# A change to a kernel

A Trainium2 kernel in raw Bass for eight cores. Each change is traced through the code before it is run; then its result is given, and at the end why.

## The inputs

From the reference program:

~~~python
kernel_name = 'mk_conv_seq_d1_conv_nchw256_4ce75c'
_drawn_inputs = setup_inputs
def setup_inputs(seed: int = 0):
    np.random.seed(seed)
    _w = jnp.asarray
    def _rec_inputs():
        import jax
        import jax.numpy as jnp
        _gk = jax.random.key(seed)
        x = -0.0002928 + 1 * jax.random.normal(jax.random.fold_in(_gk, 1), (4, 256, 64, 64), jnp.float32)
        return x
    x = _rec_inputs()
    def _L0_conv_setup():
        import jax, jax.numpy as jnp
        import numpy as np
        EPS = 1e-05
        key = jax.random.key(seed)
        ks = jax.random.split(key, 6)
        B, C, H, W = (4, 256, 64, 64)
        Cr = C // 4
        return {'x': jax.random.normal(ks[0], (B, C, H, W), dtype=jnp.float32), 'gamma': jax.random.normal(ks[1], (1,), dtype=jnp.float32), 'w1': jax.random.normal(ks[2], (Cr, C), dtype=jnp.float32) * 0.05, 'b1': jax.random.normal(ks[3], (Cr,), dtype=jnp.float32) * 0.05, 'w2': jax.random.normal(ks[4], (C, Cr), dtype=jnp.float32) * 0.05, 'b2': jax.random.normal(ks[5], (C,), dtype=jnp.float32) * 0.05}
    _L0_conv_all = _L0_conv_setup()
    _L0_conv_in = {k: v for k, v in _L0_conv_all.items() if k in ('gamma', 'w1', 'b1', 'w2', 'b2', )}
    del _L0_conv_all
    return {
        "x": x,
        "L0_conv_gamma": _L0_conv_in["gamma"],
        "L0_conv_w1": _L0_conv_in["w1"],
        "L0_conv_b1": _L0_conv_in["b1"],
        "L0_conv_w2": _L0_conv_in["w2"],
        "L0_conv_b2": _L0_conv_in["b2"],
    }
def setup_inputs(seed=0):
    import zlib
    import numpy as np
    out = dict(_drawn_inputs(seed))
    spreads = {}
    factors = {'L0_conv_w1': 3.122}
    for name, (base, spread) in spreads.items():
        noise = np.random.default_rng([zlib.crc32(name.encode()), seed]).standard_normal(out[name].shape)
        drawn = base * np.exp(spread * noise) if base else spread * noise
        out[name] = jnp.asarray(drawn.astype(out[name].dtype))
    for name, factor in factors.items():
        out[name] = (out[name] * factor).astype(out[name].dtype)
    return out
~~~

## The kernel

This version passes the check below. Parts that the changes do not touch are left out, as marked.

~~~python
import math
from collections import namedtuple
from contextlib import ExitStack
import numpy as np
import concourse.bass as bass
from concourse import mybir
F32 = mybir.dt.float32
F16 = mybir.dt.float16
I32 = mybir.dt.int32
ALU = mybir.AluOpType
ACT = mybir.ActivationFunctionType
AX = mybir.AxisListType
CORES = 8
P = 128
# ... lines 15 to 26 stand in the diff
PAIR_TILES = 2
def block_order(NB):
    QB = NB // 2
    columns = [b for i in range(QB) for b in (i, QB + i)]
    return [columns[1], columns[0]] + columns[2:]
def tile_order(NB, NT, CH, slots):
    QB, QT = NB // 2, NT // 2
    tiles, accs = [], []
    v = o = 0
# ... lines 36 to 47 stand in the diff
        v += pv
        o += other
    def turn(b):
        for k in range(CH):
            add("turn", b, None, k)
    prepared = block_order(NB)
    turn(prepared[0])
    turn(prepared[1])
    for g in range((NT - QT) // GROUP):
        for q, blk in enumerate(b for i in range(QB) for b in (i, QB + i)):
            if g == 0 and 1 <= q and q + 1 < NB:
                turn(prepared[q + 1])
            inside = [c for c in range((blk - QB) * TPB, (blk - QB + 1) * TPB) if c >= 0]
            for t in range(GROUP):
                taken = tuple((c, unit[c, g]) for c in inside if c < g * GROUP)
                later = sorted({c // PAIR_TILES for c in inside if c >= (g + 1) * GROUP})
                kept = list(zip(later, sorted(free.pop() for _ in later)))
                unit.update({(g * GROUP + t, pair): slot for pair, slot in kept})
                add("other", QT + g * GROUP + t, blk, t, blk < QB, t == 0, t == GROUP - 1, kept=tuple(kept), taken=taken)
            if blk < QB:
                accs.append(blk)
            for c in inside:
                if c < g * GROUP:
# ... lines 71 to 76 left out
    for p in range(len(pairs) + 1):
        if p < len(pairs):
            i, j = pairs[p]
            for t in range(TPB):
                add("direct", i * TPB + t, j, t, True, t == 0, t == TPB - 1, pair=p)
            accs.append(j)
        if p >= 1:
            i, j = pairs[p - 1]
# ... lines 85 to 91 stand in the diff
        accs.append(i)
    return tiles, accs
def attention_gate_kernel(nc, xt, xq, gamma, w1t, b1, w2t, b2, out):
    NB, _, _, C = xt.shape
    N = NB * BLK
    NT = N // P
    QB, QT = NB // 2, NT // 2
    NQ = N // 2
    R = w1t.shape[1]
    CH = C // P
    assert CH == 2 and NB == 8 and GROUP == 2
    KEEP_SLOTS = 32
    KEEP_COLS = PAIR_TILES * P
    tiles, accs = tile_order(NB, NT, CH, KEEP_SLOTS)
    prepared = block_order(NB)
    place = {b: idx for idx, b in enumerate(prepared)}
    TILES = len(tiles)
    by_v = [tile for tile in tiles if tile.v is not None]
    turns = [tile for tile in tiles if tile.kind == "turn"]
    others = [tile for tile in tiles if tile.o is not None]
    ends = {tile.k: tile for tile in by_v if tile.last}
    keeping = {tile.k: n for n, tile in enumerate(tile for tile in tiles if tile.kept)}
    OTHERS = len(others)
    PER_GROUP = GROUP * NB
    GROUPS = OTHERS // PER_GROUP
    OWN0 = TILES - QB * TPB
    OWN_ACC0 = len(accs) - QB
    PAIR0 = others[-1].k + 1
    PAIRS = (OWN0 - PAIR0) // (2 * TPB)
# ... lines 121 to 127 stand in the diff
        def sb(name, shape, dt):
            return ctx.enter_context(nc.sbuf_tensor(name, shape, dt))
        def sem(name):
            return ctx.enter_context(nc.semaphore(name))
        xh = sb("xh", [P, CH, N], F16)
        xl = sb("xl", [P, CH, N], F16)
        xTh = sb("xTh", [P, NT, C], F16)
        xTl = sb("xTl", [P, NT, C], F16)
        store = sb("store", [P, EXP_SLOTS, BLK], F32)
        x_in = store[:, 0:NB * TPB * C // BLK, :].rearrange("p s n -> p (s n)").rearrange("p (i t c) -> p i t c", i=NB, t=TPB)
        y = store[:, 0:QB * CH, :].rearrange("p (j k) n -> p j k n", j=QB)
        wh = store[:, QB * CH:QB * CH + N // (2 * BLK), :].rearrange("p s n -> p (s n)").bitcast(F16)
# ... lines 140 to 146 stand in the diff
        xTn = keep[:, 0:TURN_SLOTS * TPB * C // KEEP_COLS, :].rearrange("p s n -> p (s n)").rearrange(
            "p (u t c) -> p u t c", u=TURN_SLOTS, t=TPB)
        s_mem = keep[:, 0:2 * TPB * BLK // KEEP_COLS, :].rearrange("p s n -> p (s n)").rearrange(
            "p (u t n) -> p u t n", u=2, t=TPB)
        t_ring = sb("t_ring", [P, EXPONENTS, BLK], F32)
        e_ring = sb("e_ring", [P, RING, BLK], F32)
        eh_ring = sb("eh_ring", [P, RING, BLK], F16)
        el_ring = sb("el_ring", [P, RING, BLK], F16)
        s_wide = eh_ring[:].rearrange("p i (t j) -> p i t j", t=TPB)
        searched = e_ring[:, 0:TPB * C // BLK, :].rearrange("p s n -> p (s n)").rearrange("p (t c) -> p t c", t=TPB)
        identf = sb("identf", [P, P], F32)
# ... lines 158 to 164 stand in the diff
        half = sb("half", [P, NT], F32)
        r0 = sb("r0", [P, NT], F32)
        r1 = sb("r1", [P, NT], F32)
        r2 = sb("r2", [P, NT], F32)
        r3 = sb("r3", [P, NT], F32)
        rs = sb("rs", [P, NT], F32)
        offset = sb("offset", [P, 2 * TPB], F32)
        d1 = sb("d1", [P, NT], F32)
        scol = sb("scol", [P, NT], F32)
        nbias = sb("nbias", [P, NT], F32)
        vmin = sb("vmin", [P, 1], F32)
        low = sb("low", [1, 1], F32)
        flag = sb("flag", [1, 1], I32)
        smax = sb("smax", [P, NB], F32)
        srow = sb("srow", [P, NT], F32)
# ... lines 180 to 185 stand in the diff
        w_pair = sb("w_pair", [P, NT, 2], F16)
        x_row = sb("x_row", [1, CH, C], F32)
        xsum = sb("xsum", [P, CH], F32)
        osum = sb("osum", [P, CH], F32)
# ... lines 190 to 192 left out
        pool_in = sb("pool_in", [P, CH], F32)
        w1T = sb("w1T", [P, CH, R], F32)
        w2T = sb("w2T", [R, C], F32)
        b1c = sb("b1c", [R, 1], F32)
        b2c = sb("b2c", [P, CH], F32)
        nb2 = sb("nb2", [P, CH], F32)
        gam = sb("gam", [P, 1], F32)
        hid = sb("hid", [R, 1], F32)
        ez = sb("ez", [P, CH], F32)
        ez1 = sb("ez1", [P, CH], F32)
# ... lines 203 to 214 stand in the diff
        x_ld = [sem(f"x_ld{i}") for i in range(NB)]
        par_in = sem("par_in")
        consts = sem("consts")
        par_done = sem("par_done")
# ... lines 219 to 228 left out
        xsum_done = sem("xsum_done")
# ... lines 230 to 247 left out
        s_ready = sem("s_ready")
        row_exp = sem("row_exp")
        sub_done = sem("sub_done")
        copy_done = sem("copy_done")
# ... lines 252 to 265 stand in the diff
        rchain = sem("rchain")
        wh_cast = sem("wh_cast")
        wl_cast = sem("wl_cast")
        wcol_ps = sem("wcol_ps")
        wh_done = sem("wh_done")
        wp_done = sem("wp_done")
# ... lines 272 to 280 left out
        y_pool = sem("y_pool")
        gated = sem("gated")
        y_out = sem("y_out")
# ... lines 284 to 292 stand in the diff
            eng.sem_inc(passed, 1)
        def copies_by(tile):
            if tile.pair is not None:
                return len(keeping) + tile.pair * TPB + tile.t + 1
            return len(keeping) + PAIRS * TPB + tile.blk * (TPB - 1) + min(tile.t + 1, TPB - 1)
        def cols(blk):
            return slice(blk * BLK, (blk + 1) * BLK)
        @block.sync
        def _(sp):
            for i, b in enumerate(prepared):
                sp.dma_start(x_in[:, i], xt[b]).then_inc(x_ld[i], 16)
            sp.dma_start(w1T[:], w1t.rearrange("(k p) r -> p k r", p=P)).then_inc(par_in, 16)
            sp.dma_start(w2T[:], w2t).then_inc(par_in, 16)
            sp.dma_start(b1c[:], b1.rearrange("(r a) -> r a", a=1)).then_inc(par_in, 16)
# ... lines 307 to 321 left out
        @block.gpsimd
        def _(pool):
            nc.gpsimd.memset(identf[:], 0.0).then_inc(consts, 1)
# ... lines 325 to 331 stand in the diff
            def power(n):
                pool.wait_ge(ve_done, n + 1)
                s = slice(2 * n * TPB, 2 * (n + 1) * TPB)
                nc.gpsimd.tensor_tensor(r0[:, s], ve[:, s], half[:, s], ALU.pow).then_inc(pow_done, 1)
            def low_transposed(i):
                wait_apart(pool, (xTh_done, i + 1))
# ... lines 338 to 352 stand in the diff
            power(2)
            power(3)
            low_transposed(1)
# ... lines 356 to 365 stand in the diff
                nc.gpsimd.tensor_tensor(y[:, QB - 1, k, :], y[:, QB - 1, k, :], weight[:, cols(k)], ALU.add
                                        ).then_inc(y_pool, 1)
        @block.scalar
        def _(act):
            act.wait_ge(consts, 6)
            nc.scalar.copy(identh[:], identf[:]).then_inc(par_done, 1)
            def normalise(i):
                act.wait_ge(rs_done, 1)
                for t in range(TPB):
                    n = i * TPB + t
                    last = nc.scalar.activation(xTn[:, i, t, :], x_in[:, i, t, :], ACT.Identity, bias=offset[:, n:n + 1],
                                                scale=rs[:, n:n + 1])
                last.then_inc(norm_act, 1)
            def high_transposed(i):
                act.wait_ge(*normalised(i))
                n = prepared[i] * TPB
                nc.scalar.copy(xTh[:, n:n + TPB, :], xTn[:, i % TURN_SLOTS]).then_inc(xTh_done, 1)
            def high(tile):
                act.wait_ge(s_ready, tile.k + 1)
                nc.scalar.copy(xh[:, tile.t, cols(tile.row)], ps[:, tile.bank, :]).then_inc(xh_done, 1)
            def shifts(i):
                act.wait_ge(turned_ps, i + 1)
                nc.scalar.copy(shift[:, cols(i)], ps[:, ACC + i, :]).then_inc(shift_done, 1)
            for i in range(2):
                normalise(i)
            for tile in tiles[:TURNED]:
# ... lines 392 to 396 left out
            nc.scalar.mul(nb2[:], b2c[:], -1.0).then_inc(par_done, 1)
            act.wait_ge(xs_ps, 1)
            nc.scalar.copy(x_row[:], ps[0:1, SUM_BANK, :].rearrange("p (t c) -> p t c", t=CH)).then_inc(xrow_done, 1)
# ... lines 400 to 402 left out
            def keep_rows(tile):
                if tile.o == PER_GROUP:
                    act.wait_ge(xTl_done, NB)
# ... lines 406 to 412 left out
                to = keep[:, slot:slot + step * (n - 1) + 1:step, :]
                frm = ps[:, tile.bank, a:a + n * KEEP_COLS].rearrange("p (s n) -> p s n", s=n)
                nc.scalar.copy(to, frm).then_inc(copy_done, 1)
            def row_exps(tile):
                g = tile.o // PER_GROUP
                act.wait_ge(s_ready, tile.k + 1)
                if tile.v is not None:
                    act.wait_ge(sub_done, tile.v + 1)
                if tile.o >= EXP_SLOTS:
                    act.wait_ge(w_done, tile.o - EXP_SLOTS + 1)
                elif tile.o < PER_GROUP:
                    act.wait_ge(*normalised(tile.o // 2))
                if g >= 2 and tile.o % PER_GROUP == 0:
                    act.wait_ge(zrow_done, g - 1)
                n = column(tile.row)
                nc.scalar.activation(store[:, tile.o % EXP_SLOTS, :], ps[:, tile.bank, :], ACT.Exp,
                                     bias=nbias[:, n:n + 1], scale=float(2.0 ** (-2 * XS)),
                                     accum_out=z_part[:, g % 2, tile.t, tile.blk:tile.blk + 1]).then_inc(row_exp, 1)
            def keep_scores(tile):
                act.wait_ge(s_ready, tile.k + 1)
                act.wait_ge(sub_done, tile.v + 1)
                if tile.pair is not None:
                    nc.scalar.copy(s_mem[:, tile.pair % 2, tile.t, :], ps[:, tile.bank, :]).then_inc(copy_done, 1)
                elif tile.t < TPB - 1:
                    later = slice((tile.t + 1) * P, BLK)
                    nc.scalar.copy(s_mem[:, tile.blk % 2, tile.t, later], ps[:, tile.bank, later]).then_inc(copy_done, 1)
            def exps(v):
                act.wait_ge(sub_done, v + 1)
                if v >= RING:
# ... lines 442 to 449 stand in the diff
                nc.scalar.copy(wh[:, cols(j)], weight[:, cols(j)]).then_inc(wh_cast, 1)
            for tile in tiles[TURNED:]:
                if tile.kind == "turn":
                    high(tile)
                    if tile.t == CH - 1 and place[tile.row] + 1 < NB:
                        high_transposed(place[tile.row] + 1)
                if tile.kind == "direct":
                    keep_scores(tile)
                if tile.v is not None:
                    exps(tile.v)
# ... lines 460 to 476 stand in the diff
            for k in range(CH):
                nc.scalar.activation(weight[:, cols(k)], cacc[:, k, cols(QB - 1)], ACT.Copy, scale=gcw[:, k:k + 1]
                                     ).then_inc(gated, 1)
        @block.vector
        def _(dve):
# ... lines 482 to 496 left out
            def guarded(n):
                dve.wait_ge(ag_done, 2 * (n + 1))
                s = slice(2 * n * TPB, 2 * (n + 1) * TPB)
                nc.vector.tensor_scalar(ve[:, s], mv[:, s, 1], EPS, None, ALU.add).then_inc(ve_done, 1)
            def inverse_roots(i, j):
                s = slice(i * TPB, j * TPB)
                dve.wait_ge(pow_done, j // 2)
                dve.wait_ge(ve_done, j // 2)
                chained(nc.vector.tensor_tensor(r1[:, s], r0[:, s], r0[:, s], ALU.mult))
                chained(nc.vector.tensor_tensor(r2[:, s], r1[:, s], ve[:, s], ALU.mult))
                chained(nc.vector.tensor_scalar(r3[:, s], r2[:, s], -0.5 * 2 ** XS, 1.5 * 2 ** XS, ALU.mult, ALU.add))
                chained(nc.vector.tensor_tensor(rs[:, s], r3[:, s], r0[:, s], ALU.mult))
            def tokens(to, i):
                for t in range(TPB):
                    n = i * TPB + t
                    last = nc.vector.tensor_scalar(to[:, t, :], x_in[:, i, t, :], mv[:, n, 0:1], rs[:, n:n + 1],
                                                   ALU.subtract, ALU.mult)
# ... lines 514 to 520 left out
            def low_channels(tile):
                dve.wait_ge(xh_done, place[tile.row] * CH + tile.t + 1)
                nc.vector.tensor_tensor(xl[:, tile.t, cols(tile.row)], ps[:, tile.bank, :], xh[:, tile.t, cols(tile.row)],
                                        ALU.subtract).then_inc(xl_done, 1)
            dve.wait_ge(consts, 6)
# ... lines 526 to 543 left out
            nc.vector.tensor_reduce(vmin[:], mv[:, :, 1], AX.X, ALU.min).then_inc(vmin_done, 1)
            for tile in tiles[:TURNED]:
                low_channels(tile)
            dve.wait_ge(ve_done, NB // 2)
# ... lines 548 to 551 left out
            nc.vector.tensor_reduce(low[:], ps[0:1, MIN_BANK, 0:P], AX.X, ALU.min).then_inc(fchain, 1)
# ... lines 553 to 560 left out
            with dve.If_ne(search, 0):
                dve.wait_ge(dchain, count[0])
                for i in range(NB):
# ... lines 564 to 567 left out
                    nc.vector.tensor_copy(xh[:, :, cols(prepared[i])], ps[:, ACC:ACC + CH, :]).then_inc(mx_xh, 1)
                for r in range(NT):
# ... lines 570 to 575 left out
                    nc.vector.tensor_reduce(srow[:, n:n + 1], smax[:], AX.X, ALU.max).then_inc(mx_chain, 1)
# ... lines 577 to 579 left out
                nc.vector.tensor_scalar(scol[:], srow[:], 2.0 ** (-2 * XS), -ES * math.log(2.0), ALU.mult, ALU.add
                                        ).then_inc(mx_chain, 1)
                dve.wait_ge(mx_chain, NT + 2)
# ... lines 583 to 587 left out
            def sub(tile):
                dve.wait_ge(s_ready, tile.k + 1)
                if tile.o is not None and tile.o < PER_GROUP and tile.t == 0:
                    dve.wait_ge(shift_done, tile.blk + 1)
                if tile.v >= EXPONENTS:
                    dve.wait_ge(e_done, tile.v - EXPONENTS + 1)
                nc.vector.scalar_tensor_tensor(t_ring[:, tile.v % EXPONENTS, :], ps[:, tile.bank, :], float(2.0 ** (-2 * XS)),
                                               shift[:, cols(tile.blk)], ALU.mult, ALU.subtract).then_inc(sub_done, 1)
            def low_part(v):
                dve.wait_ge(e_done, v + 1)
                if v >= RING:
                    dve.wait_ge(pv_done, v - RING + 1)
                nc.vector.tensor_tensor(el_ring[:, v % RING, :], e_ring[:, v % RING, :], eh_ring[:, v % RING, :],
                                        ALU.subtract).then_inc(el_done, 1)
            def add_context(tile):
                n, bank = tile.acc, acc_bank(tile.acc)
                dve.wait_ge(pv_done, tile.v + 1)
                to = cacc[:, :, cols(tile.blk)]
                if n < QB:
                    nc.vector.tensor_copy(to, ps[:, bank:bank + CH, :]).then_inc(acc_done, 1)
                else:
                    dve.wait_ge(acc_done, n)
                    nc.vector.tensor_tensor(to, to, ps[:, bank:bank + CH, :], ALU.add).then_inc(acc_done, 1)
            def row_sums(g):
                dve.wait_ge(row_exp, (g + 1) * PER_GROUP)
                nc.vector.tensor_reduce(z_row[:, g % 2, :], z_part[:, g % 2], AX.X, ALU.add).then_inc(zrow_done, 1)
                dve.wait_ge(zrow_done, g + 1)
                nc.vector.reciprocal(rz_row[:, g % 2, :], z_row[:, g % 2, :]).then_inc(rzrow_done, 1)
                dve.wait_ge(rzrow_done, g + 1)
            def add_weight(tile):
                g = tile.o // PER_GROUP
                to = weight[:, cols(tile.blk)]
# ... lines 620 to 622 left out
                if g == 0 and tile.t == 0:
                    nc.vector.tensor_scalar(to, frm, rz_row[:, 0, 0:1], None, ALU.mult).then_inc(w_done, 1)
                else:
# ... lines 626 to 637 stand in the diff
                nc.vector.tensor_copy(rz_wide[:].rearrange("p a t j -> p (a t) j"),
                                      rz_pair[:].rearrange("p a t -> p (a t)").unsqueeze(2).broadcast_to([P, 2 * TPB, P])
                                      ).then_inc(rz_done, 1)
            def normalise_context(i):
                dve.wait_ge(zb_done, i + 1)
# ... lines 643 to 649 stand in the diff
                nc.vector.tensor_tensor(wl[:, cols(j)], weight[:, cols(j)], wh[:, cols(j)], ALU.subtract).then_inc(wl_cast, 1)
            waiting = None
            for k in range(TURNED, TILES + LAG + 2):
                tile = tiles[k] if k < TILES else None
                if tile is not None and tile.v is not None:
# ... lines 655 to 661 stand in the diff
                    low_channels(tile)
                    continue
                before = tiles[k - 2] if k < TILES else None
                if before is not None and before.kind == "turn" and before.t == CH - 1 and 2 <= place[before.row] < NB - 2:
                    normalise(place[before.row] + 2)
                w = k - PAIR0 + OTHERS if tile is None or tile.o is None else tile.o
                if 0 <= w - W_LAG < OTHERS:
# ... lines 669 to 695 stand in the diff
            nc.vector.tensor_reduce(ctot[:], csum[:], AX.X, ALU.add).then_inc(gchain, 1)
            dve.wait_ge(gchain, 3)
            nc.vector.tensor_tensor(pool_in[:], ctot[:], base[:], ALU.add).then_inc(pin_done, 1)
            dve.wait_ge(ez_done, CH)
            nc.vector.tensor_scalar(ez1[:], ez[:], 1.0, None, ALU.add).then_inc(gchain, 1)
            dve.wait_ge(gchain, 4)
            nc.vector.reciprocal(cw[:], ez1[:]).then_inc(gchain, 1)
            dve.wait_ge(gchain, 5)
            dve.wait_ge(par_in, 16 * 5)
            nc.vector.tensor_scalar(gcw[:], cw[:], gam[:], None, ALU.mult).then_inc(gchain, 1)
            dve.wait_ge(gchain, 6)
            for j in range(QB - 1):
                dve.wait_ge(y_ld[j], 16)
                for k in range(CH):
                    nc.vector.scalar_tensor_tensor(y[:, j, k, :], cacc[:, k, cols(j)], gcw[:, k:k + 1], y[:, j, k, :],
                                                   ALU.mult, ALU.add).then_inc(y_done, 1)
        @block.tensor
        def _(pe):
            def sums_x(i):
                pe.wait_ge(x_ld[i], 16)
                for t in range(0, TPB, CH):
                    last = nc.tensor.matmul(ps[0:1, SUM_BANK, :], ones[:], x_in[:, i, t:t + CH, :].rearrange("p t c -> p (t c)"),
                                            start=(i == 0 and t == 0), stop=(i == NB - 1 and t == TPB - CH))
                return last
            def turned_shifts(i):
                pe.wait_ge(wide_done, i + 1)
                for t in range(TPB):
                    last = nc.tensor.matmul(ps[:, ACC + i, t * P:(t + 1) * P], s_wide[:, i, t, :], identh[:],
                                            start=True, stop=True)
                last.then_inc(turned_ps, 1)
            def free_bank(tile):
                before = tile.before
                if before is None:
# ... lines 729 to 733 left out
                if before.kept:
                    pe.wait_ge(copy_done, keeping[before.k] + 1)
                if before.kind == "direct":
                    pe.wait_ge(copy_done, copies_by(before))
                if before.v is not None:
                    pe.wait_ge(sub_done, before.v + 1)
            def turned(tile):
                free_bank(tile)
                pe.wait_ge(*normalised(place[tile.row]))
                for t in range(TPB):
                    last = nc.tensor.transpose(ps[:, tile.bank, t * P:(t + 1) * P],
                                               xTn[:, place[tile.row] % TURN_SLOTS, t, tile.t * P:(tile.t + 1) * P], identf[:])
                last.then_inc(s_ready, 1)
            def scores(tile):
                free_bank(tile)
                if tile.o is not None and tile.o < PER_GROUP and tile.t == 0:
                    pe.wait_ge(xl_done, CH * max(2, place[tile.blk] + 1))
                m, slot = tile.row * P, tile.bank
                if tile.kind == "other":
                    kept = [keep[:, unit, :] for _, unit in tile.taken]
                    copies = sum(1 for at in keeping if at < tile.k - tile.o % PER_GROUP)
                else:
                    kept = [s_mem[:, tile.blk % 2, u, :] for u in range(tile.t if tile.pair is None else 0)]
                    copies = copies_by(tile) - (tile.t < TPB - 1)
                new = len(kept) * P
                if new < BLK:
                    n = tile.blk * BLK + new
                    for k in range(CH):
                        for a, c in ((xh, xh), (xh, xl), (xl, xh)):
                            last = nc.tensor.matmul(ps[:, slot, new:], a[:, k, m:m + P], c[:, k, n:n + BLK - new],
                                                    start=(k == 0 and a is xh and c is xh), stop=(k == CH - 1 and a is xl))
                if kept:
                    pe.wait_ge(copy_done, copies)
                for i, scored in enumerate(kept):
                    last = nc.tensor.transpose(ps[:, slot, i * P:(i + 1) * P], scored[:, tile.t * P:(tile.t + 1) * P], identf[:])
                last.then_inc(s_ready, 1)
            def flipped(tile):
                free_bank(tile)
                pe.wait_ge(copy_done, len(keeping) + (tile.pair + 1) * TPB)
                for i in range(TPB):
                    last = nc.tensor.transpose(ps[:, tile.bank, i * P:(i + 1) * P],
                                               s_mem[:, tile.pair % 2, i, tile.t * P:(tile.t + 1) * P], identf[:])
# ... lines 776 to 784 stand in the diff
                if tile.o == 2 * PER_GROUP:
                    pe.wait_ge(xTl_done, NB)
                for k in range(CH):
                    for a, c in ((xTh, eh_ring), (xTl, eh_ring), (xTh, el_ring)):
# ... lines 789 to 836 stand in the diff
            for i in range(4):
                sums_x(i)
            for tile in tiles[:TURNED]:
                turned(tile)
            for i in range(4, NB):
# ... lines 842 to 848 left out
            with pe.If_ne(search, 0):
                pe.wait_ge(xrow_done, 1)
                for i in range(NB):
# ... lines 852 to 854 left out
                    for k in range(CH):
                        for t in range(TPB):
                            last = nc.tensor.transpose(ps[:, ACC + k, t * P:(t + 1) * P], searched[:, t, k * P:(k + 1) * P],
                                                       identf[:])
                    last.then_inc(mx_turn, 1)
                pe.wait_ge(mx_xh, NB)
                for r in range(NT):
                    for u in range(2):
                        if r or u:
                            pe.wait_ge(mx_done, 2 * r + u)
                        for j in range(QB):
                            for k in range(CH):
                                last = nc.tensor.matmul(ps[:, ACC + j, :], xh[:, k, r * P:(r + 1) * P],
                                                        xh[:, k, cols(u * QB + j)], start=(k == 0), stop=(k == CH - 1))
                        last.then_inc(mx_s, 1)
            for k in range(TURNED, TILES + LAG):
                if k < TILES:
                    if tiles[k].kind == "turn":
                        turned(tiles[k])
                    elif tiles[k].kind == "flip":
                        flipped(tiles[k])
                    else:
                        scores(tiles[k])
                if k == TURNED + GROUP - 1:
                    pe.wait_ge(par_done, 1)
                    pe.wait_ge(xrow_done, 1)
# ... lines 881 to 908 stand in the diff
    import concourse.bacc as bacc
    from concourse.bass_utils import run_bass_kernel_spmd
    x = np.asarray(x)
    B, C, H, W = x.shape
    N = H * W
    NB, QB, CH = N // BLK, N // BLK // 2, C // P
# ... lines 915 to 922 left out
    for core in range(CORES):
        b, h = divmod(core, CORES // B)
        tokens = np.roll(x[b].reshape(C, N), -h * (N // 2), axis=1)
        xt = np.ascontiguousarray(tokens.reshape(C, NB, TPB, P).transpose(1, 3, 2, 0))
        xq = np.ascontiguousarray(tokens[:, :N // 2].reshape(CH, P, QB, BLK).transpose(2, 1, 0, 3))
        in_maps.append({"xt": xt, "xq": xq, **same})
    nc = bacc.Bacc("TRN2", target_bir_lowering=False, num_devices=1)
    args = [nc.dram_tensor(name, a.shape, mybir.dt.from_np(a.dtype), kind="ExternalInput").ap()
            for name, a in in_maps[0].items()]
# ... lines 932 to 934 left out
    halves = [np.asarray(r["out"]).transpose(2, 1, 0, 3).reshape(C, N // 2) for r in res]
    per = CORES // B
    return np.stack([np.concatenate(halves[b * per:(b + 1) * per], axis=1) for b in range(B)]).reshape(B, C, H, W)
~~~

## The check

Each version is built for the chip and then run in the instruction-level simulator with its race detector on. The run must end, and the outputs must be finite and agree with the reference within bounds. A version can fail by a data race, a semaphore race, a deadlock, NaN or inf, wrong values, a read of memory that it has not written, or a refusal by the build. The simulator fills memory that was never written with NaN and refuses most reads of bytes that still belong to an earlier tile.

## Change 1, to the kernel above

~~~diff
--- before.py
+++ after.py
@@ -15,12 +15,14 @@
 BLK = 512
 TPB = BLK // P
 RING = 4
+BANKS = 3
 EXPONENTS = 2
 LAG = 4
 EPS = 1e-5
 XS = 6
 ES = 13
 ZS = ES + 12
+Z_DOWN = 12
 VAR_SAFE = 1e-3
 Tile = namedtuple("Tile", "k kind row blk t v acc first last o kept taken pair bank before")
 GROUP = 2
@@ -36,12 +38,11 @@
     free = list(range(slots))
     unit = {}
     holds = {}
-    own0 = None
     def add(kind, row, blk, t, pv=False, first=False, last=False, kept=(), taken=(), pair=None):
         nonlocal v, o
         other = kind == "other"
         k = len(tiles)
-        bank = k % RING if own0 is None else (k - own0) % (RING - 1)
+        bank = k % BANKS
         tiles.append(Tile(k, kind, row, blk, t, v if pv else None, len(accs) if pv else None, first, last,
                           o if other else None, kept, taken, pair, bank, holds.get(bank)))
         holds[bank] = tiles[-1]
@@ -85,7 +86,6 @@
             for t in range(TPB):
                 add("flip", j * TPB + t, i, t, True, t == 0, t == TPB - 1, pair=p - 1)
             accs.append(i)
-    own0 = len(tiles)
     for i in range(QB):
         for t in range(TPB):
             add("direct", i * TPB + t, i, t, True, t == 0, t == TPB - 1)
@@ -121,7 +121,13 @@
     TURNED = 2 * CH
     EXP_SLOTS = PER_GROUP + 2
     W_LAG = PER_GROUP + 1
-    pool_low = [tile.v for tile in by_v if tile.o is not None and tile.o >= 2 * PER_GROUP and tile.t == GROUP - 1]
+    CAST0 = PAIR0 + W_LAG + 1
+    W_AT = CAST0 + NB + 3
+    O_AT = W_AT + 3
+    HT = NT // 2
+    by_blk = {b: [tile.v for tile in by_v if tile.blk == b] for b in range(QB)}
+    PARTS = len(by_blk[0])
+    z_col = {v: b * PARTS * TPB + n * TPB for b, vs in by_blk.items() for n, v in enumerate(vs)}
     def column(row):
         return place[row // TPB] * TPB + row % TPB
     with ExitStack() as ctx:
@@ -140,7 +146,6 @@
         wl = store[:, QB * CH + N // (2 * BLK):QB * CH + N // BLK, :].rearrange("p s n -> p (s n)").bitcast(F16)
         cacc = sb("cacc", [P, CH, NQ], F32)
         weight = sb("weight", [P, N], F32)
-        zsum = sb("zsum", [P, NQ], F32)
         shift = sb("shift", [P, NQ], F16)
         TURN_SLOTS = 3
         keep = sb("keep", [P, KEEP_SLOTS, KEEP_COLS], F32)
@@ -158,7 +163,7 @@
         identh = sb("identh", [P, P], F16)
         ones = sb("ones", [P, 1], F32)
         ones16 = sb("ones16", [P, 1], F16)
-        zones = sb("zones", [P, 1], F32)
+        zones = sb("zones", [P, 1], F16)
         stats = sb("stats", [P, NT, 6], F32)
         mv = sb("mv", [P, NT, 2], F32)
         ve = sb("ve", [P, NT], F32)
@@ -180,6 +185,7 @@
         z_part = sb("z_part", [P, 2, GROUP, NB], F32)
         z_row = sb("z_row", [P, 2, GROUP], F32)
         rz_row = sb("rz_row", [P, 2, GROUP], F32)
+        zr = sb("zr", [P, TPB], F32)
         rz = sb("rz", [P, TPB], F32)
         rz_pair = sb("rz_pair", [P, 2, TPB], F16)
         rz_wide = sb("rz_wide", [P, 2, TPB, P], F16)
@@ -203,12 +209,15 @@
         cw = sb("cw", [P, CH], F32)
         gcw = sb("gcw", [P, CH], F32)
         ps = ctx.enter_context(nc.psum_tensor("ps", [P, 8, BLK], F32))
-        ACC = RING
-        SIDE = RING - 1
+        ZB = BANKS
+        ACC = BANKS + 1
         SUM_BANK, MIN_BANK = 7, 6
-        W_COL, H_COL, Z_COL = TPB, TPB + NT, TPB + NT + 1
-        def side_bank(i):
-            return SIDE if i < QB - 1 else 1
+        O_COL = (PARTS - TPB) * TPB
+        W_COL = PARTS * TPB + O_COL
+        H_COL, Z_COL = 0, 1
+        assert PARTS * TPB * QB == BLK and 3 * CH <= TPB * TPB
+        def wide_bank(i):
+            return acc_bank(OWN_ACC0 + i) if i < QB - 1 else 0
         def acc_bank(n):
             return ACC + CH * (n % 2)
         passed = sem("passed")
@@ -252,14 +261,12 @@
         eh_done = sem("eh_done")
         e_done = sem("e_done")
         el_done = sem("el_done")
-        el_pool = sem("el_pool")
-        z_done = sem("z_done")
         pv_done = sem("pv_done")
         acc_done = sem("acc_done")
         zrow_done = sem("zrow_done")
         rzrow_done = sem("rzrow_done")
         w_done = sem("w_done")
-        zs_done = sem("zs_done")
+        z_read = sem("z_read")
         rz_done = sem("rz_done")
         zb_done = sem("zb_done")
         cn_done = sem("cn_done")
@@ -284,9 +291,8 @@
         block = ctx.enter_context(nc.Block())
         def normalised(i):
             return (norm_act, i + 1) if i < 2 else (norm_done, i - 1)
-        def low_known(v):
-            of_pool = sum(u <= v for u in pool_low)
-            return (el_pool, of_pool) if v in pool_low else (el_done, v + 1 - of_pool)
+        def w_cols(h):
+            return slice(W_COL + h * PARTS * TPB, W_COL + h * PARTS * TPB + HT)
         def wait_apart(eng, *waits):
             for s, value in waits:
                 eng.wait_ge(s, value)
@@ -325,7 +331,7 @@
             nc.gpsimd.memset(half[:], -0.5).then_inc(consts, 1)
             nc.gpsimd.memset(ones[:], 1.0).then_inc(consts, 1)
             nc.gpsimd.memset(ones16[:], 1.0).then_inc(consts, 1)
-            nc.gpsimd.memset(zones[:], float(2.0 ** -ZS)).then_inc(consts, 1)
+            nc.gpsimd.memset(zones[:], float(2.0 ** -Z_DOWN)).then_inc(consts, 1)
             pool.wait_ge(consts, 5)
             nc.gpsimd.affine_select(out=identf[:], in_=identf[:], compare_op=ALU.not_equal, fill=1.0, base=0,
                                     pattern=[[-1, P]], channel_multiplier=1).then_inc(consts, 1)
@@ -338,15 +344,6 @@
                 n = prepared[i] * TPB
                 nc.gpsimd.tensor_tensor(xTl[:, n:n + TPB, :], xTn[:, i % TURN_SLOTS], xTh[:, n:n + TPB, :], ALU.subtract
                                         ).then_inc(xTl_done, 1)
-            def low_part(v):
-                wait_apart(pool, (e_done, v + 1), (pv_done, v - RING + 1))
-                nc.gpsimd.tensor_tensor(el_ring[:, v % RING, :], e_ring[:, v % RING, :], eh_ring[:, v % RING, :],
-                                        ALU.subtract).then_inc(el_pool, 1)
-            def add_sums(tile):
-                wait_apart(pool, (e_done, tile.v + 1), (z_done, tile.v + 1))
-                to = zsum[:, cols(tile.blk)]
-                nc.gpsimd.tensor_tensor(to, to, e_ring[:, tile.v % RING, :], ALU.add).then_inc(z_done, 1)
-            nc.gpsimd.memset(zsum[:], 0.0).then_inc(z_done, 1)
             power(0)
             power(1)
             low_transposed(0)
@@ -356,10 +353,6 @@
             for tile in tiles[TURNED:]:
                 if tile.kind == "turn" and tile.t == CH - 1:
                     low_transposed(place[tile.row])
-                if tile.v in pool_low:
-                    low_part(tile.v)
-                if tile.v is not None:
-                    add_sums(tile)
             wait_apart(pool, (y_ld[QB - 1], 16))
             for k in range(CH):
                 wait_apart(pool, (gated, k + 1))
@@ -442,8 +435,7 @@
                     act.wait_ge(pv_done, v - RING + 1)
                 nc.scalar.activation(eh_ring[:, v % RING, :], t_ring[:, v % EXPONENTS, :], ACT.Exp).then_inc(eh_done, 1)
                 if v >= RING:
-                    act.wait_ge(*low_known(v - RING))
-                    act.wait_ge(z_done, v - RING + 2)
+                    act.wait_ge(el_done, v - RING + 1)
                 nc.scalar.activation(e_ring[:, v % RING, :], t_ring[:, v % EXPONENTS, :], ACT.Exp).then_inc(e_done, 1)
             def high_weight(j):
                 act.wait_ge(w_done, OTHERS)
@@ -460,17 +452,18 @@
                 if tile.kind == "other":
                     row_exps(tile)
                     keep_rows(tile)
-                if 0 <= tile.k - (OWN0 - 2 * NB) < NB:
-                    high_weight(tile.k - (OWN0 - 2 * NB))
-                if tile.k == OWN0 + 2:
+                if 0 <= tile.k - CAST0 < NB:
+                    high_weight(tile.k - CAST0)
+                if tile.k == W_AT:
                     act.wait_ge(wcol_ps, 1)
-                    nc.scalar.copy(w_pair[:, :, 0], ps[:, SIDE, W_COL:W_COL + NT]).then_inc(wh_done, 1)
+                    for h in range(2):
+                        nc.scalar.copy(w_pair[:, h * HT:(h + 1) * HT, 0], ps[:, ZB, w_cols(h)]).then_inc(wh_done, 1)
             act.wait_ge(h_ps, 1)
-            nc.scalar.activation(hid[:], ps[0:R, SIDE, H_COL:H_COL + 1], ACT.Relu, bias=b1c[:], scale=1.0 / N
+            nc.scalar.activation(hid[:], ps[0:R, ZB, H_COL:H_COL + 1], ACT.Relu, bias=b1c[:], scale=1.0 / N
                                  ).then_inc(hid_done, 1)
             act.wait_ge(z_ps, 1)
             for k in range(CH):
-                nc.scalar.activation(ez[:, k:k + 1], ps[:, SIDE, Z_COL + k:Z_COL + k + 1], ACT.Exp, bias=nb2[:, k:k + 1],
+                nc.scalar.activation(ez[:, k:k + 1], ps[:, ZB, Z_COL + k:Z_COL + k + 1], ACT.Exp, bias=nb2[:, k:k + 1],
                                      scale=-1.0).then_inc(ez_done, 1)
             act.wait_ge(gchain, 6)
             act.wait_ge(wl_cast, NB)
@@ -626,12 +619,18 @@
                     nc.vector.scalar_tensor_tensor(to, frm, rz_row[:, g % 2, tile.t:tile.t + 1], to, ALU.mult, ALU.add
                                                    ).then_inc(w_done, 1)
             def own_sums(i):
-                dve.wait_ge(zs_done, i + 1)
-                nc.vector.reciprocal(rz[:], ps[:, side_bank(i), 0:TPB]).then_inc(rchain, 1)
+                dve.wait_ge(pv_done, by_blk[i][-1] + 1)
+                n = i * PARTS * TPB
+                nc.vector.tensor_reduce(zr[:], ps[:, ZB, n:n + PARTS * TPB].rearrange("p (x b) -> p b x", b=TPB), AX.X, ALU.add
+                                        ).then_inc(z_read, 1)
+                dve.wait_ge(z_read, i + 1)
+                nc.vector.reciprocal(rz[:], zr[:]).then_inc(rchain, 1)
                 dve.wait_ge(rchain, 3 * i + 1)
-                nc.vector.tensor_copy(rz_pair[:, 0, :], rz[:]).then_inc(rchain, 1)
+                up = float(2.0 ** (ZS - Z_DOWN))
+                nc.vector.tensor_scalar(rz_pair[:, 0, :], rz[:], up, None, ALU.mult).then_inc(rchain, 1)
                 dve.wait_ge(rchain, 3 * i + 2)
-                nc.vector.tensor_tensor(rz_pair[:, 1, :], rz[:], rz_pair[:, 0, :], ALU.subtract).then_inc(rchain, 1)
+                nc.vector.scalar_tensor_tensor(rz_pair[:, 1, :], rz[:], up, rz_pair[:, 0, :], ALU.mult, ALU.subtract
+                                               ).then_inc(rchain, 1)
                 dve.wait_ge(rchain, 3 * i + 3)
                 if i:
                     dve.wait_ge(zb_done, i)
@@ -643,7 +642,7 @@
                 dve.wait_ge(acc_done, OWN_ACC0 + i + 1)
                 for k in range(CH):
                     to = cacc[:, k, cols(i)]
-                    nc.vector.scalar_tensor_tensor(to, to, float(2.0 ** -(XS + ZS)), ps[:, side_bank(i), :], ALU.mult, ALU.mult,
+                    nc.vector.scalar_tensor_tensor(to, to, float(2.0 ** -(XS + ZS)), ps[:, wide_bank(i), :], ALU.mult, ALU.mult,
                                                    accum_out=csum[:, k, i:i + 1]).then_inc(cn_done, 1)
             def low_weight(j):
                 dve.wait_ge(wh_cast, j + 1)
@@ -655,7 +654,9 @@
                     sub(tile)
                 if waiting is not None:
                     low_part(waiting)
-                waiting = tile.v if tile is not None and tile.v not in pool_low else None
+                waiting = tile.v if tile is not None else None
+                if k - LAG - 1 == TILES - 1:
+                    own_sums(QB - 1)
                 if k - LAG - 1 in ends:
                     add_context(ends[k - LAG - 1])
                 if tile is not None and tile.kind == "turn":
@@ -669,27 +670,26 @@
                     add_weight(others[w - W_LAG])
                 if w % PER_GROUP == 0 and 1 <= w // PER_GROUP <= GROUPS:
                     row_sums(w // PER_GROUP - 1)
-                if 0 <= k - 1 - (OWN0 - 2 * NB) < NB:
-                    low_weight(k - 1 - (OWN0 - 2 * NB))
-                if k == OWN0 + 3:
-                    dve.wait_ge(wh_done, 1)
-                    nc.vector.tensor_tensor(w_pair[:, :, 1], ps[:, SIDE, W_COL:W_COL + NT], w_pair[:, :, 0], ALU.subtract
-                                            ).then_inc(wp_done, 1)
-                if k == OWN0 + TPB + 1:
+                if 0 <= k - 1 - CAST0 < NB:
+                    low_weight(k - 1 - CAST0)
+                if k == W_AT + 1:
+                    dve.wait_ge(wh_done, 2)
+                    for h in range(2):
+                        nc.vector.tensor_tensor(w_pair[:, h * HT:(h + 1) * HT, 1], ps[:, ZB, w_cols(h)],
+                                                w_pair[:, h * HT:(h + 1) * HT, 0], ALU.subtract).then_inc(wp_done, 1)
+                if k == O_AT + 1:
                     dve.wait_ge(o_ps, 1)
-                    nc.vector.tensor_reduce(osum[:], ps[:, SIDE, 0:2 * CH].rearrange("p (k a) -> p k a", k=CH),
+                    nc.vector.tensor_reduce(osum[:], ps[:, ZB, O_COL:O_COL + 2 * CH].rearrange("p (k a) -> p k a", k=CH),
                                             AX.X, ALU.add).then_inc(gchain, 1)
-                    nc.vector.tensor_copy(xsum[:], ps[:, SIDE, 2 * CH:3 * CH]).then_inc(xsum_done, 1)
+                    nc.vector.tensor_copy(xsum[:], ps[:, ZB, O_COL + 2 * CH:O_COL + 3 * CH]).then_inc(xsum_done, 1)
                     dve.wait_ge(gchain, 1)
                     dve.wait_ge(xsum_done, 1)
                     nc.vector.scalar_tensor_tensor(base[:], osum[:], float(2.0 ** -XS), xsum[:], ALU.mult, ALU.add
                                                    ).then_inc(gchain, 1)
                 after = k - LAG - OWN0
-                if after > TPB and after % TPB == 1 and after // TPB <= QB - 1:
+                if after >= TPB and after % TPB == 0 and after // TPB <= QB - 1:
                     own_sums(after // TPB - 1)
-                if after == QB * TPB - 1:
-                    own_sums(QB - 1)
-                if after > TPB and after % TPB == 3 and after // TPB <= QB - 1:
+                if after >= TPB and after % TPB == 2 and after // TPB <= QB - 1:
                     normalise_context(after // TPB - 1)
             normalise_context(QB - 1)
             dve.wait_ge(cn_done, QB * CH)
@@ -776,9 +776,11 @@
                 last.then_inc(s_ready, 1)
             def context(tile):
                 bank = acc_bank(tile.acc)
-                pe.wait_ge(*low_known(tile.v))
+                pe.wait_ge(el_done, tile.v + 1)
                 if tile.first and tile.acc >= 2:
                     pe.wait_ge(acc_done, tile.acc - 1)
+                if tile.first and tile.acc >= OWN_ACC0 + 2:
+                    pe.wait_ge(cn_done, CH * (tile.acc - OWN_ACC0 - 1))
                 if tile.v == 0:
                     pe.wait_ge(xTl_done, 1)
                     pe.wait_ge(shift_done, QB)
@@ -789,48 +791,51 @@
                         last = nc.tensor.matmul(ps[:, bank + k, :], a[:, tile.row, k * P:(k + 1) * P], c[:, tile.v % RING, :],
                                                 start=(tile.first and a is xTh and c is eh_ring),
                                                 stop=(tile.last and c is el_ring))
-                last.then_inc(pv_done, 1)
-            def gather_sums(i):
-                pe.wait_ge(z_done, by_v[-1].v + 2 - (QB - 1 - i) * TPB)
-                if i == QB - 1:
-                    pe.wait_ge(sub_done, by_v[-1].v)
-                    pe.wait_ge(copy_done, copies_by(by_v[-1]))
-                elif i:
-                    pe.wait_ge(cn_done, CH * i)
-                else:
+                if tile.k > W_AT - LAG:
+                    pe.wait_ge(wp_done, 2)
+                if tile.k > O_AT - LAG:
                     pe.wait_ge(gchain, 1)
                     pe.wait_ge(xsum_done, 1)
-                for t in range(TPB):
-                    last = nc.tensor.matmul(ps[:, side_bank(i), t:t + 1], zsum[:, i * BLK + t * P:i * BLK + (t + 1) * P], zones[:],
-                                            start=True, stop=True)
-                last.then_inc(zs_done, 1)
+                if tile.k >= OWN0 + TPB:
+                    pe.wait_ge(z_read, tile.blk)
+                for b in range(TPB):
+                    at = z_col[tile.v] + b
+                    for c in (eh_ring, el_ring):
+                        last = nc.tensor.matmul(ps[:, ZB, at:at + 1], c[:, tile.v % RING, b * P:(b + 1) * P], zones[:],
+                                                start=(c is eh_ring), stop=(c is el_ring))
+                last.then_inc(pv_done, 1)
             def spread_sums(i):
                 pe.wait_ge(rz_done, i + 1)
+                if i < QB - 1:
+                    pe.wait_ge(acc_done, OWN_ACC0 + i + 1)
+                else:
+                    pe.wait_ge(sub_done, by_v[-1].v + 1)
+                    pe.wait_ge(copy_done, copies_by(by_v[-1]))
                 for t in range(TPB):
                     for a in range(2):
-                        last = nc.tensor.matmul(ps[:, side_bank(i), t * P:(t + 1) * P], rz_wide[:, a, t, :], identh[:],
+                        last = nc.tensor.matmul(ps[:, wide_bank(i), t * P:(t + 1) * P], rz_wide[:, a, t, :], identh[:],
                                                 start=(a == 0), stop=(a == 1))
                 last.then_inc(zb_done, 1)
             def weight_columns():
                 pe.wait_ge(wl_cast, NB)
-                pe.wait_ge(sub_done, tiles[OWN0 - 1].v + 1)
                 for t in range(NT):
+                    at = w_cols(t // HT).start + t % HT
                     for w in (wh, wl):
-                        last = nc.tensor.matmul(ps[:, SIDE, W_COL + t:W_COL + t + 1], w[:, t * P:(t + 1) * P], ones16[:],
+                        last = nc.tensor.matmul(ps[:, ZB, at:at + 1], w[:, t * P:(t + 1) * P], ones16[:],
                                                 start=(w is wh), stop=(w is wl))
                 last.then_inc(wcol_ps, 1)
             def other_sums():
-                pe.wait_ge(wp_done, 1)
+                pe.wait_ge(wp_done, 2)
                 for k in range(CH):
-                    o = 2 * k
+                    o = O_COL + 2 * k
                     for t in range(NT):
-                        nc.tensor.matmul(ps[:, SIDE, o:o + 2], xTh[:, t, k * P:(k + 1) * P], w_pair[:, t, :],
+                        nc.tensor.matmul(ps[:, ZB, o:o + 2], xTh[:, t, k * P:(k + 1) * P], w_pair[:, t, :],
                                          start=(t == 0), stop=False)
-                        last = nc.tensor.matmul(ps[:, SIDE, o:o + 1], xTl[:, t, k * P:(k + 1) * P], w_pair[:, t, 0:1],
+                        last = nc.tensor.matmul(ps[:, ZB, o:o + 1], xTl[:, t, k * P:(k + 1) * P], w_pair[:, t, 0:1],
                                                 start=False, stop=(t == NT - 1))
                 for k in range(CH):
                     for t in range(CH):
-                        last = nc.tensor.matmul(ps[:, SIDE, 2 * CH + k:2 * CH + k + 1], x_row[0:1, t, k * P:(k + 1) * P],
+                        last = nc.tensor.matmul(ps[:, ZB, O_COL + 2 * CH + k:O_COL + 2 * CH + k + 1], x_row[0:1, t, k * P:(k + 1) * P],
                                                 ones[0:1, :], start=(t == 0), stop=(t == CH - 1))
                 last.then_inc(o_ps, 1)
             pe.wait_ge(consts, 6)
@@ -881,28 +886,24 @@
                     for i in range(QB):
                         turned_shifts(i)
                 after = k - LAG - OWN0
-                if k - LAG == TILES - 1:
-                    gather_sums(QB - 1)
                 done = tiles[k - LAG]
                 if done.v is not None:
                     context(done)
-                if k == OWN0 + 1:
+                if k == W_AT:
                     weight_columns()
-                if k == OWN0 + TPB:
+                if k == O_AT:
                     other_sums()
-                if after >= TPB and after % TPB == 0:
-                    gather_sums(after // TPB - 1)
-                if after >= TPB and after % TPB == 2:
+                if after >= TPB and after % TPB == 1:
                     spread_sums(after // TPB - 1)
             spread_sums(QB - 1)
             pe.wait_ge(pin_done, 1)
             for k in range(CH):
-                last = nc.tensor.matmul(ps[0:R, SIDE, H_COL:H_COL + 1], w1T[:, k, :], pool_in[:, k:k + 1],
+                last = nc.tensor.matmul(ps[0:R, ZB, H_COL:H_COL + 1], w1T[:, k, :], pool_in[:, k:k + 1],
                                         start=(k == 0), stop=(k == CH - 1))
             last.then_inc(h_ps, 1)
             pe.wait_ge(hid_done, 1)
             for k in range(CH):
-                last = nc.tensor.matmul(ps[:, SIDE, Z_COL + k:Z_COL + k + 1], w2T[:, k * P:(k + 1) * P], hid[:],
+                last = nc.tensor.matmul(ps[:, ZB, Z_COL + k:Z_COL + k + 1], w2T[:, k * P:(k + 1) * P], hid[:],
                                         start=True, stop=True)
             last.then_inc(z_ps, 1)
 def kernel(x, L0_conv_gamma, L0_conv_w1, L0_conv_b1, L0_conv_w2, L0_conv_b2):
~~~

### Trace

1. The diff in order.
- Constants: `BANKS = 3`, `Z_DOWN = 12`. Score banks become `k % BANKS` everywhere; `own0` goes.
- `pool_low` goes; `CAST0`, `W_AT`, `O_AT`, `HT`, `by_blk`, `PARTS`, `z_col` come.
- `zsum` goes; `zones` becomes F16; `zr` comes.
- `SIDE` becomes `ZB` (bank 3), with new column offsets; `wide_bank` replaces `side_bank`.
- `el_pool`, `z_done`, `zs_done` go; `z_read` comes.
- GpSimd loses `low_part`, `add_sums` and a memset.
- ScalarE: the e_ring wait, the cast time and the `w_pair` copy change.
- VectorE: `own_sums`, `w_pair`, `osum` and their schedule change.
- TensorE: `context` adds the sums; `gather_sums` goes; `spread_sums`, `weight_columns`, `other_sums` and the tail move.

2. Counts. Turn tiles 16, other tiles 8·16 = 128, directs and flips 24 + 24, own tiles 16: TILES = 208. PAIR0 = 144, OWN0 = 192, CAST0 = 162, W_AT = 173, O_AT = 176. Each block has 16 + 12 + 4 = 32 parts, so PARTS·TPB·QB = 512, and the assertion holds. O_COL = 112, W_COL = 240; `w_cols` gives 240–255 and 368–383. accs number 32 + 12 + 4 = 48, so OWN_ACC0 = 44, on banks 4 and 5.

3. Do the borrowed columns hold live sums? Columns 112–127, 240–255 and 368–383 are the last four parts of blocks 0, 1 and 2. Those are the own tiles, k ≥ 192, whose contexts run from PE step 196. The borrowers are read by steps 174 and 177. Live sums are untouched, and the own parts overwrite the borrowed data.

4. Does `start=(c is eh_ring)` harm other columns of bank 3? The Trainium skill's PSUM page says first_mm clears bits of the whole bank, not data. Each column's eh and el matmuls are adjacent, and finished columns are never accumulated again. `other_sums` keeps each k group open alone on an in-order queue. Data survives.

5. Bank 3 collisions around W_AT. At PE step 173, `context(169)` precedes `weight_columns`. Step 174 runs `scores(174)` in bank 0, then `context(170)`; as 170 > 169 it meets `pe.wait_ge(wp_done, 2)` before its sums. ScalarE reads after wcol_ps; VectorE waits `wh_done` 2 and raises wp_done twice. `other_sums` also waits 2. At step 177 `context(173)` waits gchain 1 and xsum_done 1, which follow both VectorE reads. No unordered access.

6. Can those waits cycle? VectorE at 174 first does `sub(174)`, whose scores precede the stalled context, then `low_part` of tile 173, needing pv_done of tile 169, issued at step 173. ScalarE's copy at tile 173 follows `exps(173)`, needing the same pv. At 177, `low_part` of 176 needs the context of 172, issued at 176. It progresses.

7. Earlier casts. `add_weight` of others[127] falls at w = 144, k = 160. `high_weight` begins at tile 162 and waits `w_done` 128; wh and wl lie in store slots 8–15, whose last readers are those additions. `low_weight` runs at k = 163..170 behind wh_cast, so wl_cast reaches 8 before step 173 needs it.

8. Own blocks. `own_sums(0)` at VectorE k = 200 waits the pv of tile 195, issued at PE 199. PE 200 runs `context(196)`, whose sums wait z_read 1. VectorE reaches that reduction after `sub(200)`, `low_part` of 199 (needs the context of 195) and `add_context`. The same holds at 204 and 208; `own_sums(3)` at k = 212 is the last and waits pv_done 128. The PE loop ends at 211 with `context(207)`. Bank 3 is not written while it is reduced.

9. The wide banks. `spread_sums(0)` at PE 201 writes bank 4 after acc_done 45, while own block 1 accumulates in 6 and 7. Block 2 starts at 204 in banks 4 and 5 and waits cn_done 2, raised by `normalise_context(0)` at VectorE 202 behind zb_done 1. Block 3 waits cn_done 4, raised at 206. The last spread uses bank 0 after every sub and copy. `own_sums(3)` precedes the last `add_context` but needs only pv_done and zb_done 3, given at PE 209. No collision, no cycle.

10. Rings after the removals. Every v passes VectorE `low_part`, so el_done equals v + 1. e_ring's only reader in the tile loop now is `low_part`; ScalarE waits `el_done` v − RING + 1. eh and el are read by the context and sum matmuls, and pv_done now sits on the last of these. Complete.

11. Three score banks. `scores(k)` needs tile k − 3 freed by sub, copy or exponential, or, for a turn tile, by VectorE's low channels. Those need contexts no later than k − 8, all issued. At k = 7 the holder is tile 4, whose sub needs shift_done; `turned_shifts` is issued at k = 5. Fine.

12. Startup: turn tile 3 now reuses bank 0 from tile 0, so PE waits for VectorE's low channels of tile 0, which come after vmin. Could VectorE's preparation wait on tile 3? The turn branch of `free_bank`, ScalarE's early order and the early `normalise` calls are among the omitted lines. Printed lines show vmin needing variances only, and tile 0 needing xh_done 1; no cycle is shown.

13. Values. `zones` is 2^-12, exact in fp16. zr = sum·2^-12, and rz·2^13 = 2^25/sum, the scale that 2^-ZS gave before. eh + el replaces e to within fp16 residue. The reduction view `p (x b) -> p b x` sums x for each 128-column chunk b, matching `at = z_col[tile.v] + b`. The matmul puts column tokens on output partitions, as `rz_wide` expects.

14. Operand rules: fp16 with fp16 in the sums, one PSUM input per VectorE instruction, fp32 PSUM. zr, rz and rz_pair are chained by z_read, rchain and the intervening zb_done. consts still reaches 6. `H_COL` and `Z_COL` are written after pin_done, past the last reduction.

15. The riskiest new access is `own_sums` reading bank 3 while TensorE streams sums into it; `pe.wait_ge(z_read, tile.blk)` together with the pv_done wait closes it. The omitted startup lines leave a small chance of a deadlock. The forecast is a pass.

Verdict before the run: it passes the check (chance of passing: 82 in 100).

### Result

The version passed the check. It also gave the right result on a Trainium2 chip.

## Why change 1 passed

A near version deadlocked:

~~~text
DeadlockException: Deadlock detected!
simulate(): machine quiescent with 44 timeline(s) still parked — deadlock:
  core 0 I-1265: parked on SemWait { wait: SyncWait { sync_type: semaphore, id: 148, ant_name: Some("pv_done"), wait_mode: sem_ge_imm, wait_value: Some(90), wait_reg: None }, receive_overhead_ns: 8 }
  core 0 I-139: parked on SemWait { wait: SyncWait { sync_type: semaphore, id: 176, ant_name: Some("gated"), wait_mode: sem_ge_imm, wait_value: Some(1), wait_reg: None }, receive_overhead_ns: 8 }
[cut]
~~~

From that version to this one:

~~~diff
--- before.py
+++ after.py
@@ -792,7 +792,7 @@
                                                 start=(tile.first and a is xTh and c is eh_ring),
                                                 stop=(tile.last and c is el_ring))
-                if tile.k >= W_AT - LAG:
+                if tile.k > W_AT - LAG:
                     pe.wait_ge(wp_done, 2)
-                if tile.k >= O_AT - LAG:
+                if tile.k > O_AT - LAG:
                     pe.wait_ge(gchain, 1)
                     pe.wait_ge(xsum_done, 1)
@@ -887,11 +887,11 @@
                         turned_shifts(i)
                 after = k - LAG - OWN0
+                done = tiles[k - LAG]
+                if done.v is not None:
+                    context(done)
                 if k == W_AT:
                     weight_columns()
                 if k == O_AT:
                     other_sums()
-                done = tiles[k - LAG]
-                if done.v is not None:
-                    context(done)
                 if after >= TPB and after % TPB == 1:
                     spread_sums(after // TPB - 1)
~~~

The change most easily breaks where `weight_columns()` borrows bank 3 while `context` streams sums into it.

Code rule: with `RING` 4, `exps(v)` waits, after `sub_done` and before its exponentials, for `pv_done` to reach v - 3. ScalarE reaches its `w_pair` copy at tile 173 only after `exps` there. PAIR0 is 144 and 64 v's precede it, so tile 173 has v 93 and waits `pv_done` 90, raised by tile 169's context.

The passing version issues `context(done)` for tile 169 before `weight_columns()`, and `if tile.k > W_AT - LAG:` exempts 169 from `wp_done`. From tile 170 on, the wait keeps sums out of bank 3 until both engines have read it.

In the near version `>=` makes tile 169 itself wait `wp_done` 2 before raising its `pv_done`. `wp_done` needs `wh_done`, which needs ScalarE past `exps(93)`: a cycle. The message shows `pv_done` parked at 90, exactly that wait; I-1265 is likely ScalarE. GpSimd's `gated` wait is downstream.

The `O_AT` pair would close a like cycle: tile 172's context would wait `gchain`, while VectorE's `low_part` of tile 176 waits for that context. Not run.

The trace in hindsight. Step 6 decided it: it asked whether the new waits cycle, and found ScalarE's copy at tile 173 and VectorE's `low_part` both needing tile 169's `pv_done`, "issued at step 173", ahead of the wait. Step 5 gave the matching fact that tile 170 is the first guarded. The near version's parked 90 confirms that count. Step 15 named another access, `own_sums` on bank 3, as riskiest; its `z_read` closure also holds. Step 12 rested on left-out startup lines, and steps 11 and 12 on a partly hidden `free_bank`; the pass settles those doubts about deadlock. Banks, columns, `OWN_ACC0` 44 and the `own_sums` steps recount correctly.

To carry over. When a pipelined loop pauses a stream to lend its PSUM bank, find the last stream item that the borrowing engines need before they reach their reads, and check that this item is issued before the borrow and exempt from the wait for its end.
